# A change to a kernel

A Trainium2 kernel in raw Bass. Each change is traced through the code before it is run; then its result is given, and at the end why.

## The inputs

The reference program's inputs, by name, type and shape:

~~~text
L0_attn_x3d: float32 [16, 256, 128]
L0_attn_nu_log: float32 [32]
L0_attn_theta_log: float32 [32]
L0_attn_B_re: float32 [32, 128]
L0_attn_B_im: float32 [32, 128]
L0_attn_C_re: float32 [128, 32]
L0_attn_C_im: float32 [128, 32]
L0_attn_D_mat: float32 [128, 128]
L0_attn_W1: float32 [128, 512]
L0_attn_W2: float32 [512, 128]
L0_attn_res_logit: float32 []
L0_ffn_Wg: float32 [128, 8]
L0_ffn_W1: float32 [8, 128, 512]
L0_ffn_b1: float32 [8, 512]
L0_ffn_W2: float32 [8, 512, 128]
L0_ffn_b2: float32 [8, 128]
~~~

## The kernel

This version passes the check below. Parts that the changes do not touch are left out, as marked.

~~~python
from contextlib import ExitStack
import concourse.bass as bass
from concourse import mybir
P = 128
F32 = mybir.dt.float32
F32R = mybir.dt.float32r
U32 = mybir.dt.uint32
I32 = mybir.dt.int32
ALU = mybir.AluOpType
ACT = mybir.ActivationFunctionType
AX_X = mybir.AxisListType.X
D = 128
NS = 32
H = 512
HB = H // P
E = 8
CHUNK = 512
QT = CHUNK // P
ROW = D + 2
EPS = 1e-5
ROUND = 1.5 * 2.0**23
# ... lines 22 to 32 stand in the diff
    if isinstance(value, int) and value <= 0:
        return
    eng.wait_ge(sem, value)
def build(nc, x, nu_log, theta_log, B_re, B_im, C_re, C_im, D_mat, W1, W2, res_logit,
          Wg, FW1, fb1, FW2, fb2, out):
    NSEQ, S, _ = x.shape
    T = NSEQ * S
    NCH = T // CHUNK
    NT = T // P
    assert sum(PARTS) == NCH
    tiles = [QT * n for n in PARTS]
    slots = [(2 * n * P + E * (SLOTS - 1)) // SLOTS for n in tiles]
    tile0 = [0, tiles[0]]
    slot0 = [0, slots[0]]
    MT = sum(slots)
    MMAX = max(slots)
    NTP = max(tiles)
    starts = [0, PARTS[0]]
# ... lines 51 to 53 left out
    with ctx:
        def sb(name, shape, dt=F32):
            return ctx.enter_context(nc.sbuf_tensor(name, shape, dt))
        def sem(name):
            return ctx.enter_context(nc.semaphore(name))
# ... lines 59 to 61 left out
        XT_PS, BU_PS, Y_PS, Z_PS, R_PS, LG_PS = bank[0], bank[1], bank[2], bank[5], bank[6], bank[7]
        H_PS = [bank[3], bank[4]]
        XTB_PS, ZB_PS, YB_PS = bank[0], [bank[1], bank[2]], [bank[5], bank[6]]
        ident = sb("ident", [P, P])
        ones = sb("ones", [P, P])
        before = sb("before", [P, P])
        rev = sb("rev", [P, E])
        tok = sb("tok", [P, NT])
        dump = sb("dump", [P, MT * SQ])
        jio = sb("jio", [P, MMAX])
        restart = sb("restart", [P, E * NTP])
        zeros = sb("zeros", [P, 4 * ROW])
# ... lines 74 to 80 left out
        exps = sb("exps", [P, 4])
        negnu = sb("negnu", [P, 1])
        decay = sb("decay", [P, 1])
        om = sb("om", [P, 1])
# ... lines 85 to 91 stand in the diff
        tin = sb("tin", [P, S])
        rdec = sb("rdec", [P, 2, S])
        sgl = sb("sgl", [P, 4])
        ball, dm = early[:, 0:P], early[:, P:2 * P]
        cc = early[:, 2 * P:4 * P].rearrange("p (a n) -> p a n", a=2)
        cre, cim = early[:, 4 * P:4 * P + NS], early[:, 4 * P + NS:4 * P + 2 * NS]
# ... lines 98 to 104 left out
        fst = late[:, 2 * CHUNK:4 * CHUNK].rearrange("p (a h) -> p a h", a=2)
# ... lines 106 to 108 left out
        work = sb("work", [P, max(YO * SLOTS, 11 * CHUNK)])
        pt, ut, qc, qs = (work[:, n * CHUNK:(n + 1) * CHUNK] for n in range(4))
        xr = work[:, 4 * CHUNK:6 * CHUNK].rearrange("p (k q d) -> p k q d", k=2, q=QT)
        xt32 = work[:, 6 * CHUNK:9 * CHUNK].rearrange("p (k n) -> p k n", k=3)
        aw_st = work[:, 9 * CHUNK:11 * CHUNK].rearrange("p (a h) -> p a h", a=2)
        yo = work[:, 0:YO * SLOTS].rearrange("p (m q d) -> p m q d", m=YO, q=SQ)
# ... lines 115 to 123 left out
        rstd = sb("rstd", [P, NT])
        nmr = sb("nmr", [P, QT])
        rows = sb("rows", [P, 2, NT, ROW])
        bst = rows[0:E, 0].rearrange("p t r -> p (t r)")[:, 0:H + D]
        lg = sb("lg", [P, NT, E])
        m12 = sb("m12", [P, 2, NTP])
        s12 = sb("s12", [P, 2, NTP])
        n = NTP * E
        oh = late[:, 0:2 * n].rearrange("p (k t e) -> p k t e", k=2, e=E)
        lg2, dst = (late[:, i * n:(i + 1) * n].rearrange("p (t e) -> p t e", e=E) for i in (2, 3))
        hits, incl = (late[:, i * n:(i + 1) * n] for i in (4, 5))
        eq, sc = (early[:, i * n:(i + 1) * n].rearrange("p (t e) -> p t e", e=E) for i in range(2))
        dk = sb("dk", [P, 2, NTP])
        slot_i = sb("slot_i", [P, 2, NT], U32)
        xin, xex = (early[:, 2 * n + i * NTP * (E + 1):2 * n + (i + 1) * NTP * (E + 1)] for i in range(2))
        den = sb("den", [P, NTP])
        rden = sb("rden", [P, NTP])
        cnt = sb("cnt", [P, 8, E])
        at = 2 * n + 2 * NTP * (E + 1)
        cmp = early[:, at:at + MMAX * E].rearrange("p (m e) -> p m e", e=E)
        ej = sb("ej", [P, MMAX])
        ej7 = sb("ej7", [P, MMAX])
# ... lines 146 to 152 stand in the diff
        wslot = sb("wslot", [P, MT * SQ])
        dest = sb("dest", [P, MT * SQ], U32)
        sent = rows[:, 1].rearrange("p t r -> p (t r)")
        def y01(c):
            place, at = (sent, c) if c < PARTS[0] else (work, c - PARTS[0])
            return place[:, 2 * at * CHUNK:2 * (at + 1) * CHUNK].rearrange("p (a n) -> p a n", a=2)
        r3, res = (late[:, n * 2 * CHUNK:(n + 1) * 2 * CHUNK].rearrange("p (k q d) -> p k q d", k=2, q=QT) for n in range(2))
        f_st6 = early[:, 0:12 * QT].rearrange("p (k q n) -> p k q n", k=2, q=QT)
        f_mv = early[:, 12 * QT:16 * QT].rearrange("p (k q n) -> p k q n", k=2, q=QT)
        f_var, f_nmean, f_rstd, f_nmr = (early[:, n * QT:(n + 2) * QT].rearrange("p (k q) -> p k q", k=2) for n in range(16, 24, 2))
        SUM_PS = ZB_PS
        names = """zero_ready const_ready par_loaded b_loaded aw_loaded
            exps_ready negnu_ready decay_ready om_ready gam_ready dve_link pool_link ones_ready sig_exp cs_ready
            tables_ready ball_ready cc_ready setup_t setup_sb w_ready wgm_ready wgc_ready fw_hi fw_lo
            xT_ready xt_sb x_hi x_lo bu_ready p_ready u_ready q_ready y_ready y_hi y_lo
            pre_a h_act hh_ready hl_ready z_ready r_ready st_ready mv_ready ve_ready rstd_ready nmr_ready
            rt_ready row0_ready row1_ready lg_ready lg_sb
# ... lines 170 to 181 stand in the diff
        def fw_src(n):
            return FW1[n] if n < E else FW2[n - E].rearrange("(c p) d -> p c d", p=P)
        def fw_stage(n):
            return fst[:, n % 2, :]
# ... lines 186 to 194 left out
        def _(sp):
            def over_states(src):
                return bass.AP(tensor=src.tensor, offset=0, ap=[[0, 4], [1, NS], [1, 1]])
            sp.dma_start(logs[:, 0:1], over_states(theta_log)).then_inc(sm["par_loaded"], 16)
            sp.dma_start(logs[:, 1:2], over_states(nu_log)).then_inc(sm["par_loaded"], 16)
            sp.dma_start(logs[:, 2:3], bass.AP(tensor=res_logit.tensor, offset=0, ap=[[0, P], [1, 1]])).then_inc(sm["par_loaded"], 16)
            for k in range(4):
                sp.dma_start(ball[k * NS:(k + 1) * NS, :], B_re if k in (0, 3) else B_im).then_inc(sm["b_loaded"], 16)
            sp.dma_start(xr[:, 0], x_t[0]).then_inc(xr_loaded[0], 16)
            sp.dma_start(cre[:], C_re).then_inc(sm["b_loaded"], 16)
            sp.dma_start(cim[:], C_im).then_inc(sm["b_loaded"], 16)
            sp.dma_start(dm[:], D_mat).then_inc(sm["b_loaded"], 16)
            sp.dma_start(xr[:, 1], x_t[1]).then_inc(xr_loaded[1], 16)
            sp.dma_start(aw_st[:, 0, :], W1).then_inc(sm["aw_loaded"], 16)
            sp.dma_start(aw_st[:, 1, :].rearrange("p (c d) -> p c d", c=HB),
                         W2.rearrange("(c p) d -> p c d", p=P)).then_inc(sm["aw_loaded"], 16)
            sp.dma_start(wg[:], Wg).then_inc(sm["bias_loaded"], 16)
            sp.dma_start(bst[:, 0:H], fb1).then_inc(sm["bias_loaded"], 16)
            sp.dma_start(bst[:, H:H + D], fb2).then_inc(sm["bias_loaded"], 16)
            def weights(n):
                wait(sp, sm["fw_lo"], n - 1)
                sp.dma_start(fw_stage_in(n), fw_src(n)).then_inc(fst_loaded[n % 2], 16)
            for n in range(2):
                weights(n)
            blocks = MT * SQ // 4
            sp.wait_ge(sm["zero_ready"], 1)
            padding = slots_d.rearrange("(p a b) r -> p a (b r)", p=P, b=4)
            def x_load(c):
                sp.wait_ge(sm["xT_ready"], c - 1)
                sp.dma_start(xr[:, c % 2], x_t[c]).then_inc(xr_loaded[c % 2], 16)
            x_load(2)
            x_load(3)
            for c in range(NCH):
                if c < PADS:
# ... lines 229 to 235 stand in the diff
            sp.wait_ge(sm["fw_lo"], NFW)
            def load(g, k):
                wait(sp, sm["xTb_ready"], g - 1)
                wait(sp, sm["meta_ready"], g - 1)
                sp.dma_start(xb[:, k], slots_d[bass.ds(g * SLOTS, SLOTS), :].rearrange("(q p) r -> p q r", p=P)).then_inc(xb_loaded[k], 16)
            def loads(a, b):
# ... lines 242 to 244 left out
                with sp.Fori(0, (b - a) // 2) as i:
                    for k in range(2):
                        load(2 * i + (a + k), (a + k) % 2)
            sp.wait_ge(sm["dispatched0"], 16 * 2 * tiles[0])
            load(0, 0)
            load(1, 1)
            loads(2, slot0[1])
            sp.wait_ge(sm["dispatched1"], 16 * 2 * tiles[1])
            loads(slot0[1], MT)
            def results(c):
# ... lines 255 to 264 stand in the diff
                sp.wait_ge(sm["f_res"], c + 1)
                sp.dma_start(out_t[c], res[:, c % 2]).then_inc(stored[c % 2], 16)
            for k in range(2):
                sp.wait_ge(stored[k], 16 * (NCH // 2))
            sp.wait_ge(sm["prefilled"], 16 * PADS)
        @block.gpsimd
        def _(pool):
# ... lines 272 to 276 left out
            pool.iota(steps[:], [[1, S]], base=0, channel_multiplier=0, allow_small_or_imprecise_dtypes=True).then_inc(sm["const_ready"], 1)
# ... lines 278 to 281 left out
            pool.tensor_tensor(negnu[:], exps[:, 1:2], minus[:, 0:1], ALU.mult).then_inc(sm["negnu_ready"], 1)
# ... lines 283 to 288 left out
            pool.tensor_tensor(exps[:, 2:3], logs[:, 2:3], minus[:, 0:1], ALU.mult).then_inc(sm["pool_link"], 1)
# ... lines 290 to 293 left out
            pool.memset(restart[:], 1.0).then_inc(sm["pool_link"], 1)
# ... lines 295 to 299 left out
            pool.iota(rev[:], [[-1, E]], base=E, channel_multiplier=0, allow_small_or_imprecise_dtypes=True)
            pool.iota(tok[:], [[P, NT]], base=0, channel_multiplier=1, allow_small_or_imprecise_dtypes=True)
            pool.iota(dump[:], [[P, MT * SQ]], base=2 * T, channel_multiplier=1, allow_small_or_imprecise_dtypes=True)
            pool.iota(jio[:], [[1, MMAX]], base=0, channel_multiplier=0, allow_small_or_imprecise_dtypes=True)
            pool.memset(restart[:, :].rearrange("p (e t) -> p e t", e=E)[:, :, 0:1], 0.0).then_inc(sm["const_ready"], 1)
            def weights(n):
# ... lines 306 to 308 left out
                pool.tensor_tensor(fw_dst(n, 1), fw_stage(n), fw_dst(n, 0).bitcast(F32), ALU.subtract).then_inc(sm["fw_lo"], 1)
            def norm(c):
                pool.wait_ge(sm["mv_ready"], QT * (c + 1))
                wait(pool, sm["row0_ready"], c)
                pool.tensor_tensor(var_e[:], mv[:, :, 1], epss[:, 0:4], ALU.add).then_inc(sm["ve_ready"], 1)
                pool.tensor_tensor(nmean[:], mv[:, :, 0], minus[:], ALU.mult)
                pool.wait_ge(sm["ve_ready"], c + 1)
                pool.tensor_tensor(rstd[:, QT * c:QT * (c + 1)], var_e[:], mhalves[:], ALU.pow).then_inc(sm["rstd_ready"], 1)
                pool.wait_ge(sm["rstd_ready"], c + 1)
                pool.tensor_tensor(nmr[:], nmean[:], rstd[:, QT * c:QT * (c + 1)], ALU.mult).then_inc(sm["nmr_ready"], 1)
            def dispatch(p, i):
# ... lines 320 to 344 stand in the diff
            pool.wait_ge(sm["route_ready"], 2)
# ... lines 346 to 354 stand in the diff
                pool.tensor_tensor(f_var[:, k], f_mv[:, k, :, 1], epss[:, 4:8], ALU.add).then_inc(sm["f_ve"], 1)
                pool.tensor_tensor(f_nmean[:, k], f_mv[:, k, :, 0], minus[:], ALU.mult)
                pool.wait_ge(sm["f_ve"], c + 1)
                pool.tensor_tensor(f_rstd[:, k], f_var[:, k], mhalves[:], ALU.pow).then_inc(sm["f_rstd"], 1)
                pool.wait_ge(sm["f_rstd"], c + 1)
                pool.tensor_tensor(f_nmr[:, k], f_nmean[:, k], f_rstd[:, k], ALU.mult).then_inc(sm["f_nmr"], 1)
            for c in range(NCH):
                final_norm(c, c % 2)
        @block.scalar
        def _(act):
# ... lines 365 to 368 left out
            def rows_of(c):
                act.wait_ge(sm["nmr_ready"], c + 1)
                for q in range(QT):
                    i = QT * c + q
                    last = act.activation(rows[:, 0, i, 0:D], R_PS[:, q * D:(q + 1) * D], ACT.Identity, bias=nmr[:, q:q + 1], scale=rstd[:, i:i + 1])
                last.then_inc(sm["row0_ready"], 1)
                act.wait_ge(sm["row0_ready"], c + 1)
                act.copy(rows[:, 1, QT * c:QT * (c + 1), 0:D], rows[:, 0, QT * c:QT * (c + 1), 0:D]).then_inc(sm["row1_ready"], 1)
# ... lines 377 to 380 left out
            def x_high(g, k):
                act.wait_ge(sm["xTb_ready"], g + 1)
                wait(act, sm["preb_ready"], HB * (g - 1))
                act.copy(xbt_h[k], XTB_PS[:, 0:SLOTS]).then_inc(sm["xb_hi"], 1)
# ... lines 385 to 401 left out
            def softmax_exp(p):
                act.wait_ge(sm["xin_ready"], p + 1)
                n = tiles[p] * (E + 1)
                act.activation(xex[:, 0:n], xin[:, 0:n], ACT.Exp).then_inc(sm["xex_ready"], 1)
# ... lines 406 to 423 left out
            def evacuate(g, k):
                act.wait_ge(sm["zb_ready"], HB * (g + 1))
                wait(act, sm["yT_ready"], g)
                act.activation(yt[:, 0:SLOTS], ZB_PS[k][:, 0:SLOTS], ACT.Identity,
                               bias=buse[:, k, HB:HB + 1]).then_inc(sm["yt_ready"], 1)
            def step(g, k, now, prev, nxt, far):
                if prev and not now:
                    evacuate(g - 1, 1 - k)
                if now:
                    act.wait_ge(sm["w2use_ready"], g + 1)
                    for b in range(HB):
                        act.wait_ge(sm["preb_ready"], HB * g + (b + 1))
                        wait(act, sm["hbl_ready"], HB * g + (b - 1))
                        act.activation(h32[:, b % 2, 0:SLOTS], H_PS[b % 2][:, 0:SLOTS], ACT.Gelu,
                                       bias=buse[:, k, b:b + 1]).then_inc(sm["gelu_b"], 1)
                        if b % 2 == 0:
                            act.wait_ge(sm["gelu_b"], HB * g + (b + 1))
                            wait(act, sm["zb_ready"], HB * g + (b + 1 - HB))
                            act.copy(ht_h[b], h32[:, b % 2, 0:SLOTS]).then_inc(sm["hbh_ready"], 1)
# ... lines 443 to 446 left out
                if prev:
                    act.wait_ge(sm["yT_ready"], g)
                    act.wait_ge(sm["meta_ready"], g)
                    for q in range(SQ):
                        i = (g - 1) * SQ + q
                        w = wslot[:, i:i + 1] if isinstance(i, int) else wslot[:, bass.ds(i, 1)]
                        last = act.activation(row_of_yo(g - 1, q), YB_PS[1 - k][:, q * D:(q + 1) * D], ACT.Copy, scale=w)
                    last.then_inc(sm["yo_ready"], 1)
            def row_of_yo(g, q):
                if isinstance(g, int):
                    return yo[:, g % YO, q, :]
                return yo[:, bass.ds(g % YO, 1), q, :].rearrange("p a d -> p (a d)")
# ... lines 459 to 470 stand in the diff
                for q in range(QT):
                    last = act.activation(res[:, k, q, :], r3[:, k, q, :], ACT.Identity, bias=f_nmr[:, k, q:q + 1], scale=f_rstd[:, k, q:q + 1])
                last.then_inc(sm["f_res"], 1)
            for c in range(NCH):
                final_apply(c, c % 2)
        @block.vector
        def _(dve):
            chain = [0]
            def link(ins):
                chain[0] += 1
                ins.then_inc(sm["dve_link"], 1)
                dve.wait_ge(sm["dve_link"], chain[0])
            dve.wait_ge(sm["exps_ready"], 1)
            link(dve.tensor_scalar(turn[:, 0:1], exps[:, 0:1], 0.15915494309189535, None, ALU.mult))
            link(dve.tensor_scalar(turn[:, 1:2], turn[:, 0:1], ROUND, -ROUND, ALU.add, ALU.add))
            link(dve.tensor_tensor(turn[:, 0:1], turn[:, 0:1], turn[:, 1:2], ALU.subtract))
            link(dve.tensor_scalar(turn[:, 2:3], turn[:, 0:1], ROUND15, -ROUND15, ALU.add, ALU.add))
            link(dve.tensor_tensor(turn[:, 3:4], turn[:, 0:1], turn[:, 2:3], ALU.subtract))
            dve.wait_ge(sm["decay_ready"], 1)
            link(dve.tensor_tensor(om[:], decay[:], decay[:], ALU.mult))
            dve.tensor_scalar(om[:], om[:], -1.0, 1.0, ALU.mult, ALU.add).then_inc(sm["om_ready"], 1)
            dve.wait_ge(sm["const_ready"], 1)
            link(dve.tensor_scalar(ph[:, 0, :], steps[:], turn[:, 2:3], None, ALU.mult))
# ... lines 494 to 498 left out
            dve.tensor_tensor(ph[:, :, :], ph2[:, :, :], cs[:, :, :], ALU.subtract).then_inc(sm["tables_ready"], 1)
# ... lines 500 to 506 left out
            dve.tensor_tensor(dt_l[:], Z_PS[:, P:2 * P], dt_h[:].bitcast(F32), ALU.subtract).then_inc(sm["setup_sb"], 1)
# ... lines 508 to 511 left out
            dve.tensor_tensor(w2_l, aw_st[:, 1, :], w2_h.bitcast(F32), ALU.subtract).then_inc(sm["w_ready"], 1)
# ... lines 513 to 525 left out
            def x_split(c):
# ... lines 527 to 530 left out
                dve.tensor_tensor(xt_l[:, c % 2, :], xt32[:, c % 3, :], xt_h[:, c % 2, :].bitcast(F32), ALU.subtract).then_inc(sm["x_lo"], 1)
            def turn_in(c):
                dve.wait_ge(sm["bu_ready"], c + 1)
                dve.tensor_tensor(two(pt), two(BU_PS[:, :]), both(tin[:, :]), ALU.mult).then_inc(sm["p_ready"], 1)
                dve.wait_ge(sm["p_ready"], c + 1)
                dve.tensor_tensor_scan(ut, rdec[:, :, :].rearrange("p a s -> p (a s)"), pt, 0.0, ALU.mult, ALU.add).then_inc(sm["u_ready"], 1)
            def turn_back(c, n):
                dve.wait_ge(sm["u_ready"], c + 1)
                wait(dve, sm["y_ready"], c)
                dve.tensor_tensor(two((qc, qs)[n]), two(ut), both(cs[:, n, :]), ALU.mult).then_inc(sm["q_ready"], 1)
            def hidden_low(c, b):
                dve.wait_ge(sm["hh_ready"], HB * c + b + 1)
                dve.tensor_tensor(h_l[:, b, :], h32[:, b % 2, :], h_h[:, b, :].bitcast(F32), ALU.subtract).then_inc(sm["hl_ready"], 1)
            def stats(c):
                dve.wait_ge(sm["rt_ready"], c + 1)
                for q in range(QT):
                    dve.bn_stats(st6[:, q, :], R_PS[:, q * D:(q + 1) * D]).then_inc(sm["st_ready"], 1)
# ... lines 548 to 552 left out
            def logits(c):
                dve.wait_ge(sm["lg_ready"], c + 1)
                dve.tensor_copy(lg[:, QT * c:QT * (c + 1), :].rearrange("p q e -> p (q e)"), LG_PS[:, 0:QT * E]).then_inc(sm["lg_sb"], 1)
            def y_low(c):
                dve.wait_ge(sm["y_hi"], c + 1)
                dve.tensor_tensor(y_l[:], Y_PS[:], y_h[:].bitcast(F32), ALU.subtract).then_inc(sm["y_lo"], 1)
# ... lines 559 to 564 stand in the diff
                hidden_low(c, 1)
                if c + 2 < NCH:
                    x_split(c + 2)
                hidden_low(c, 2)
# ... lines 569 to 574 stand in the diff
                    y_low(c + 1)
                dve.wait_ge(sm["z_ready"], HB * (c + 1))
                wait(dve, sm["rt_ready"], c)
                dve.scalar_tensor_tensor(out=rt[:], in0=Z_PS[:], scalar=sgl[:, 2:3], in1=xt32[:, c % 3, :],
                                         op0=ALU.mult, op1=ALU.add).then_inc(sm["r_ready"], 1)
                if c == NCH - 1:
                    meta(0, 0)
                    x_low(0, 0)
# ... lines 583 to 618 stand in the diff
                link(dve.tensor_scalar(cnt[:, 1, :], cnt[:, 7, :], 1.0 / SLOTS, (SLOTS - 1) / 2 / SLOTS, ALU.mult, ALU.add))
                link(dve.tensor_scalar(cnt[:, 2, :], cnt[:, 1, :], ROUND, -ROUND, ALU.add, ALU.add))
# ... lines 621 to 646 stand in the diff
            turn_back(0, 1)
            x_split(1)
            dve.wait_ge(sm["wgm_ready"], 1)
            dve.scalar_tensor_tensor(out=wgc[:], in0=LG_PS[:, 0:E], scalar=-1.0 / D, in1=wg[:], op0=ALU.mult, op1=ALU.add).then_inc(sm["wgc_ready"], 1)
# ... lines 651 to 655 left out
            def experts_of(g, n):
                at = expert[0:1, g:g + n] if isinstance(g, int) else expert[0:1, bass.ds(g, n)]
                return nc.values_load_multi_w_load_instructions(at, engines=[mybir.EngineType.DVE], min_val=0, max_val=E - 1)[1]
# ... lines 659 to 664 left out
            def weights2(g, k, e):
                wait(dve, sm["zb_ready"], HB * (g - 1))
                part_of_weights(k, e, 1)
                wait(dve, sm["yt_ready"], g - 1)
                dve.tensor_copy(buse[:, k, :], fbias[:, bass.ds(e, 1), :].rearrange("p a b -> p (a b)")).then_inc(sm["w2use_ready"], 1)
            def meta(g, k):
# ... lines 671 to 673 left out
                dve.tensor_tensor(cut(dest), xb[:, k, :, D], cut(dump), ALU.add)
                dve.tensor_copy(cut(wslot), xb[:, k, :, D + 1]).then_inc(sm["meta_ready"], 1)
            def x_low(g, k):
                dve.wait_ge(sm["xb_hi"], g + 1)
                dve.tensor_tensor(xbt_l[k], XTB_PS[:, 0:SLOTS], xbt_h[k].bitcast(F32), ALU.subtract).then_inc(sm["xb_lo"], 1)
            def step(g, k, now, prev, nxt, far):
                if now:
                    for b in range(HB):
                        if b % 2:
                            dve.wait_ge(sm["gelu_b"], HB * g + (b + 1))
                            wait(dve, sm["zb_ready"], HB * g + (b + 1 - HB))
                            dve.tensor_copy(ht_h[b], h32[:, b % 2, 0:SLOTS]).then_inc(sm["hbh1_ready"], 1)
# ... lines 686 to 688 left out
                        dve.tensor_tensor(ht_l[b], h32[:, b % 2, 0:SLOTS], ht_h[b].bitcast(F32), ALU.subtract).then_inc(sm["hbl_ready"], 1)
# ... lines 690 to 692 left out
                            x_low(g + 1, 1 - k)
                            weights2(g + 1, 1 - k, e[0])
                            meta(g + 1, 1 - k)
                        if b == 3 and far:
# ... lines 697 to 705 stand in the diff
            weights1(1, 1, e[1])
            def last_stats():
# ... lines 708 to 714 stand in the diff
                x1 = rows[:, 0, QT * c:QT * (c + 1), 0:D]
                dve.tensor_tensor(r3[:, k], SUM_PS[k][:, :].rearrange("p (q d) -> p q d", q=QT), x1, ALU.add).then_inc(sm["f_r"], 1)
                dve.wait_ge(sm["f_r"], c + 1)
                for q in range(QT):
# ... lines 719 to 723 left out
            for c in range(NCH):
                final(c, c % 2)
        @block.tensor
        def _(pe):
# ... lines 728 to 735 left out
            def products(out_, wh, wl, xh, xl, start, stop):
# ... lines 737 to 739 left out
            def x_transposed(c):
                pe.wait_ge(xr_loaded[c % 2], 16 * (c // 2 + 1))
                wait(pe, sm["xt_sb"], c)
                for q in range(QT):
                    last = pe.transpose(XT_PS[:, q * P:(q + 1) * P], xr[:, c % 2, q, :], ident[:])
                last.then_inc(sm["xT_ready"], 1)
# ... lines 746 to 749 left out
            def logits(c):
                pe.wait_ge(sm["r_ready"], c + 1)
                wait(pe, sm["lg_sb"], c)
                if c == PARTS[0] + 1:
                    pe.wait_ge(sm["rank_sb"], 1)
                for q in range(QT):
                    last = mm(LG_PS[:, q * E:(q + 1) * E], rt[:, q * P:(q + 1) * P], wgc[:], start=True, stop=True)
                last.then_inc(sm["lg_ready"], 1)
            def r_transposed(c):
                wait(pe, sm["row0_ready"], c)
                for q in range(QT):
                    last = pe.transpose(R_PS[:, q * D:(q + 1) * D], rt[:, q * P:(q + 1) * P], ident[:])
                last.then_inc(sm["rt_ready"], 1)
# ... lines 763 to 768 left out
            def chunk(c):
                pe.wait_ge(sm["y_lo"], c + 1)
                for b in range(HB):
                    wait(pe, sm["h_act"], HB * c + b - 1)
                    products(H_PS[b % 2][:], w1_h[:, b * P:(b + 1) * P], w1_l[:, b * P:(b + 1) * P], y_h[:], y_l[:],
# ... lines 774 to 779 stand in the diff
                    if b == 2 and c >= 1:
                        logits(c - 1)
                if c + 1 < NCH:
                    outputs(c + 1)
                wait(pe, sm["r_ready"], c)
                for b in range(HB):
                    if b == 2 and c + 2 < NCH:
                        inputs(c + 2)
                    if b == 3 and c == NCH - 1:
# ... lines 789 to 792 left out
                    products(Z_PS[:], w2_h[:, b * D:(b + 1) * D], w2_l[:, b * D:(b + 1) * D], h_h[:, b, :], h_l[:, b, :],
                             b == 0, b == HB - 1).then_inc(sm["z_ready"], 1)
            def ranks(p):
                pe.wait_ge(sm["const_ready"], 4)
                pe.wait_ge(sm["hits_ready"], p + 1)
                mm(LG_PS[:, 0:E], before[:], cnt[:, 0, :], start=True, stop=True)
                mm(LG_PS[:, E:2 * E], ones[:], cnt[:, 0, :], start=True, stop=True).then_inc(sm["rank_ready"], 1)
# ... lines 800 to 806 left out
            for b in range(HB + 1):
                last = pe.transpose(H_PS[0][:, b * E:(b + 1) * E], bst[:, b * P:(b + 1) * P], ident[0:E, 0:E])
            last.then_inc(sm["biasT_ready"], 1)
# ... lines 810 to 814 left out
            def xt(g, k):
                wait_loaded(pe, g, k)
                wait(pe, sm["xb_lo"], g)
                for q in range(SQ):
                    last = pe.transpose(XTB_PS[:, q * P:(q + 1) * P], xb[:, k, q, 0:D], ident[:])
                last.then_inc(sm["xTb_ready"], 1)
            def hidden(g, k, b):
                wait(pe, sm["gelu_b"], HB * g + (b - 1))
                products(H_PS[b % 2][:, 0:SLOTS], wuse[k][:, 0, b * P:(b + 1) * P], wuse[k][:, 1, b * P:(b + 1) * P],
                         xbt_h[k], xbt_l[k], True, True).then_inc(sm["preb_ready"], 1)
            def step(g, k, now, prev, nxt, far):
# ... lines 826 to 828 left out
                if prev:
                    pe.wait_ge(sm["yt_ready"], g)
                    wait(pe, sm["yo_ready"], g - 2)
                    for q in range(SQ):
                        last = pe.transpose(YB_PS[1 - k][:, q * D:(q + 1) * D], yt[:, q * P:(q + 1) * P], ident[:])
                    last.then_inc(sm["yT_ready"], 1)
                if now:
                    pe.wait_ge(sm["w2use_ready"], g + 1)
                    for b in range(HB):
# ... lines 838 to 840 left out
                            hidden(g + 1, 1 - k, 0)
                            hidden(g + 1, 1 - k, 1)
                        if b == 3 and far:
                            xt(g + 2, k)
# ... lines 845 to 853 stand in the diff
            pe.wait_ge(sm["xb_lo"], 1)
            hidden(0, 0, 0)
            hidden(0, 0, 1)
            xt(1, 1)
# ... lines 858 to 864 stand in the diff
                mm(SUM_PS[k][:], ident[:], y01(c)[:, 0], start=True, stop=False)
                mm(SUM_PS[k][:], ident[:], y01(c)[:, 1], start=False, stop=True).then_inc(sm["f_sum"], 1)
            for c in range(NCH):
                final_sum(c, c % 2)
def walk(eng, M, step, cuts):
    def one(g):
# ... lines 871 to 878 stand in the diff
        if a in cuts:
            cuts[a]()
        if b - a >= 2:
            with eng.Fori(0, (b - a) // 2) as i:
                for k in range(2):
                    step(2 * i + (a + k), (a + k) % 2, True, True, True, True)
        if (b - a) % 2:
            step(b - 1, (b - 1) % 2, True, True, True, True)
    one(M - 2)
    one(M - 1)
    one(M)
# ... lines 890 to 911 left out
~~~

## The check

Each version is built for the chip and then run in the instruction-level simulator with its race detector on. The run must end, and the outputs must be finite and agree with the reference within bounds. A version can fail by a data race, a semaphore race, a deadlock, NaN or inf, wrong values, a read of memory that it has not written, or a refusal by the build. The simulator fills memory that was never written with NaN and refuses most reads of bytes that still belong to an earlier tile. The race detector takes semaphore waits and drains, with what follows from them, as order. Queue order serves between TensorE's matmuls and transposes, except in the row-tile case below; on another engine it does not order a compute instruction's write after an earlier compute instruction's read, whatever the distance. It also counts as data races, when nothing orders them, two engines on one PSUM bank and 32-partition quadrant, reads included; two matmuls from different row tiles of one tiling mode into one bank and quadrant; and two Pool instructions in which different Q7 cores both read or both write the same 16 partitions, the cores being counted from each operand's start partition. A wait on an engine's compute instruction covers its earlier compute instructions. Most reads of SBUF or PSUM bytes last written under another tensor's name are refused, padding included.

## Change 1, to the kernel above

~~~diff
--- before.py
+++ after.py
@@ -22,11 +22,11 @@
 ROUND15 = 1.5 * 2.0**8
 TWO_PI = 6.283185
 BIG = 3.0e38
-PARTS = (3, 5)
+PARTS = (2, 6)
 SQ = 3
 SLOTS = SQ * P
 ROUTE1 = 2
-PIECES = 4
+PIECES = (0, 6, 10, 13, 16)
 PADS = 6
 YO = 21
 def wait(eng, sem, value):
@@ -85,7 +85,7 @@
         gam = sb("gam", [P, 1])
         turn = sb("turn", [P, 4])
         late = sb("late", [P, 4 * CHUNK])
-        early = sb("early", [P, 4 * P + 2 * NS + S + 2 * E])
+        early = sb("early", [P, max(4 * P + 2 * NS + S, 2 * NTP * (2 * E + 1) + MMAX * E)])
         steps = early[:, 4 * P + 2 * NS:4 * P + 2 * NS + S]
         ph, ph2 = (late[:, n * CHUNK:(n + 1) * CHUNK].rearrange("p (a s) -> p a s", a=2) for n in range(2))
         cs = sb("cs", [P, 2, S])
@@ -146,7 +146,7 @@
         expert = sb("expert", [P, MT], I32)
         ht_h = [h_h[:, b, 0:SLOTS] for b in range(HB)]
         ht_l = [h_l[:, b, 0:SLOTS] for b in range(HB)]
-        xb = late[:, 2 * CHUNK:2 * CHUNK + 2 * SQ * ROW].rearrange("p (k q r) -> p k q r", k=2, q=SQ)
+        xb = late[:, 4 * CHUNK - 2 * SQ * ROW:].rearrange("p (k q r) -> p k q r", k=2, q=SQ)
         xbt_h = [xt_h[:, k, 0:SLOTS] for k in range(2)]
         xbt_l = [xt_l[:, k, 0:SLOTS] for k in range(2)]
         yt = rt
@@ -170,12 +170,16 @@
             hits_ready rank_ready rank_sb xin_ready xex_ready route_ready
             dispatched0 dispatched1 prefilled bias_loaded biasT_ready fbias_ready
             xTb_ready meta_ready w1use_ready w2use_ready xb_hi xb_lo preb_ready gelu_b hbh_ready hbh1_ready hbl_ready
-            zb_ready yt_ready yT_ready yo_ready returned0 returned1
+            zb_ready yt_ready yT_ready yo_ready
             f_sum f_r f_st f_mv f_ve f_rstd f_nmr f_res""".split()
         sm = {n: sem(n) for n in names}
         xr_loaded = [sem(f"xr_loaded{i}") for i in range(2)]
         fst_loaded = [sem(f"fst_loaded{i}") for i in range(2)]
         xb_loaded = [sem(f"xb_loaded{i}") for i in range(2)]
+        kept = MT - YO
+        GROUP = kept // 3
+        assert kept % 3 == 0 and slots[0] <= kept
+        returned = [sem(f"returned{i}") for i in range(4)]
         y01_loaded = [sem(f"y01_loaded{i}") for i in range(NCH)]
         stored = [sem(f"stored{i}") for i in range(2)]
         NFW = 2 * E
@@ -229,7 +233,7 @@
                     a, b = blocks * c // PADS, blocks * (c + 1) // PADS
                     sp.dma_start(padding[:, a:b], zeros[:, :].rearrange("p (a n) -> p a n", a=1).to_broadcast([P, b - a, 4 * ROW])
                                  ).then_inc(sm["prefilled"], 16)
-                for n in range(min(PIECES * c + 2, NFW), min(PIECES * (c + 1) + 2, NFW)):
+                for n in range(*(min(m + 2, NFW) for m in PIECES[c:c + 2]) if c + 1 < len(PIECES) else (0,)):
                     weights(n)
                 if c + 4 < NCH:
                     x_load(c + 4)
@@ -255,10 +259,11 @@
                 src = results_d[0:2 * T, :].rearrange("(a c q p) d -> c a p q d", a=2, q=QT, p=P)[c]
                 for a in range(2):
                     sp.dma_start(y01(c)[:, a].rearrange("p (q d) -> p q d", q=QT), src[a]).then_inc(y01_loaded[c], 16)
-            sp.wait_ge(sm["returned0"], 16 * SQ * slots[0])
+            for i in range(3):
+                sp.wait_ge(returned[i], 16 * SQ * GROUP)
             for c in range(PARTS[0]):
                 results(c)
-            sp.wait_ge(sm["returned1"], 16 * SQ * slots[1])
+            sp.wait_ge(returned[3], 16 * SQ * YO)
             for c in range(PARTS[0], NCH):
                 results(c)
             for c in range(NCH):
@@ -320,25 +325,24 @@
                 for k in range(2):
                     pool.indirect_dma_start(out=slots_d, out_offset=bass.IndirectOffsetOnAxis(ap=slot_i[:, k, i:i + 1], axis=0),
                                             in_=rows[:, k, i, :], in_offset=None).then_inc(sm[f"dispatched{p}"], 16)
-            def send_back(p, j):
-                g = slot0[p] + j
+            def send_back(g):
                 pool.wait_ge(sm["yo_ready"], g + 1)
                 for q in range(SQ):
                     pool.indirect_dma_start(out=results_d, out_offset=bass.IndirectOffsetOnAxis(ap=dest[:, SQ * g + q:SQ * g + q + 1], axis=0),
-                                            in_=yo[:, g % YO, q, :], in_offset=None).then_inc(sm[f"returned{p}"], 16)
-            routed = PARTS[0] + 1
+                                            in_=yo[:, g % YO, q, :], in_offset=None).then_inc(returned[min(g // GROUP, 3)], 16)
+            routed = PARTS[0] + 2
             first = 0
             for c in range(NCH + 2):
                 if c >= 2:
                     norm(c - 2)
-                for n in range(min(PIECES * c, NFW), min(PIECES * (c + 1), NFW)):
+                for n in range(*PIECES[c:c + 2] if c + 1 < len(PIECES) else (0,)):
                     weights(n)
                 if c > routed:
                     if c == routed + 1:
                         pool.wait_ge(sm["prefilled"], 16 * PADS)
                         pool.wait_ge(sm["route_ready"], 1)
                         pool.wait_ge(sm["row1_ready"], PARTS[0])
-                    last = tiles[0] * (c - routed) // (NCH - 1 - routed) if c < NCH - 1 else tiles[0]
+                    last = min(tiles[0] * (c - routed) // 2, tiles[0])
                     for i in range(first, last):
                         dispatch(0, i)
                     first = last
@@ -346,9 +350,8 @@
             pool.wait_ge(sm["row1_ready"], NCH)
             for i in range(tile0[1], NT):
                 dispatch(1, i)
-            for p in range(2):
-                for j in range(slots[p]):
-                    send_back(p, j)
+            for g in range(MT):
+                send_back(g)
             def final_norm(c, k):
                 pool.wait_ge(sm["f_mv"], QT * c + QT)
                 wait(pool, sm["f_res"], c - 1)
@@ -459,12 +462,13 @@
             def rows_before_last():
                 rows_of(NCH - 2)
                 act.wait_ge(sm["rt_ready"], NCH)
-            def last_rows():
-                rows_of(NCH - 1)
+            def second_exp():
                 softmax_exp(1)
                 act.preload_act_table_set("gelu_and_others")
-            walk(act, MT, step, {1: rows_before_last, ROUTE1: last_rows,
-                                 YO + 1: lambda: act.wait_ge(sm["returned0"], 16 * SQ * slots[0])})
+            def sent_back(i):
+                return lambda: act.wait_ge(returned[i], 16 * SQ * GROUP)
+            walk(act, MT, step, {1: rows_before_last, ROUTE1: lambda: rows_of(NCH - 1), ROUTE1 + 2: second_exp,
+                                 **{YO + 1 + GROUP * i: sent_back(i) for i in range(3)}})
             def final_apply(c, k):
                 act.wait_ge(sm["f_nmr"], c + 1)
                 wait(act, stored[k], 8 * (c - k))
@@ -559,6 +563,8 @@
             def chunk(c):
                 if c + 1 < NCH:
                     turn_back(c + 1, 0)
+                if c == PARTS[0] + 2:
+                    route_ranks(0)
                 hidden_low(c, 0)
                 if c + 1 < NCH:
                     turn_back(c + 1, 1)
@@ -569,6 +575,12 @@
                 if c >= 1:
                     logits(c - 1)
                 hidden_low(c, 3)
+                if c == PARTS[0]:
+                    route_choice(0, 0)
+                if c == PARTS[0] + 1:
+                    route_hits(0)
+                if c == PARTS[0] + 2:
+                    route_slots(0)
                 if c + 2 < NCH:
                     turn_in(c + 2)
                 if c + 1 < NCH:
@@ -583,36 +595,44 @@
                 if c >= 1:
                     stats(c - 1)
                     aggregate(c - 1)
-            def route(p):
-                n, t0, M, g0 = tiles[p], tile0[p], slots[p], slot0[p]
+                if c == PARTS[0]:
+                    route_choice(0, 1)
+                if c == PARTS[0] + 2:
+                    route_weights(0)
+            def over_e(t, n):
+                return t.rearrange("p (n a) -> p n a", a=1).to_broadcast([P, n, E])
+            def route_choice(p, k):
+                n, t0 = tiles[p], tile0[p]
                 lgp = lg[:, t0:t0 + n, :]
-                dve.wait_ge(sm["lg_sb"], starts[p] + PARTS[p])
+                if k == 0:
+                    dve.wait_ge(sm["lg_sb"], starts[p] + PARTS[p])
+                    src = lgp
+                else:
+                    src = lg2[:, 0:n, :]
+                    link(dve.scalar_tensor_tensor(out=src, in0=oh[:, 0, 0:n, :], scalar=-BIG, in1=lgp, op0=ALU.mult, op1=ALU.add))
+                link(dve.tensor_reduce(m12[:, k, 0:n], src, AX_X, ALU.max))
+                link(dve.tensor_tensor(eq[:, 0:n, :], src, over_e(m12[:, k, 0:n], n), ALU.is_equal))
+                link(dve.tensor_tensor(sc[:, 0:n, :], eq[:, 0:n, :], rev[:, :].rearrange("p (a e) -> p a e", a=1).to_broadcast([P, n, E]), ALU.mult))
+                link(dve.tensor_reduce(s12[:, k, 0:n], sc[:, 0:n, :], AX_X, ALU.max))
+                link(dve.tensor_tensor(oh[:, k, 0:n, :], sc[:, 0:n, :], over_e(s12[:, k, 0:n], n), ALU.is_equal))
+            def route_hits(p):
+                n, t0 = tiles[p], tile0[p]
+                hv, iv = hits[:, 0:E * n], incl[:, 0:E * n]
+                link(dve.tensor_tensor(hv.rearrange("p (e t) -> p t e", e=E), oh[:, 0, 0:n, :], oh[:, 1, 0:n, :], ALU.add))
+                rs = restart[:]
+                if n != NTP:
+                    rs = cmp[:, :, :].rearrange("p a b -> p (a b)")[:, 0:E * n]
+                    link(dve.tensor_copy(rs.rearrange("p (e t) -> p e t", e=E), restart[:, :].rearrange("p (e t) -> p e t", e=E)[:, :, 0:n]))
+                xl = xin[:, 0:n * E].rearrange("p (n e) -> p n e", e=E)
+                x2 = xin[:, n * E:n * (E + 1)]
+                link(dve.tensor_tensor_scan(iv, rs, hv, 0.0, ALU.mult, ALU.add))
+                dve.tensor_copy(cnt[:, 0, :], iv.rearrange("p (e t) -> p e t", e=E)[:, :, n - 1]).then_inc(sm["hits_ready"], 1)
+                dve.tensor_tensor(xl, lg[:, t0:t0 + n, :], over_e(m12[:, 0, 0:n], n), ALU.subtract)
+                link(dve.tensor_tensor(x2, m12[:, 1, 0:n], m12[:, 0, 0:n], ALU.subtract))
                 dve.wait_ge(sm["rstd_ready"], starts[p] + PARTS[p])
-                def over_e(t):
-                    return t.rearrange("p (n a) -> p n a", a=1).to_broadcast([P, n, E])
-                link(dve.tensor_tensor(lgp, lgp, over_e(rstd[:, t0:t0 + n]), ALU.mult))
-                for k in range(2):
-                    src = lgp if k == 0 else lg2[:, 0:n, :]
-                    link(dve.tensor_reduce(m12[:, k, 0:n], src, AX_X, ALU.max))
-                    link(dve.tensor_tensor(eq[:, 0:n, :], src, over_e(m12[:, k, 0:n]), ALU.is_equal))
-                    link(dve.tensor_tensor(sc[:, 0:n, :], eq[:, 0:n, :], rev[:, :].rearrange("p (a e) -> p a e", a=1).to_broadcast([P, n, E]), ALU.mult))
-                    link(dve.tensor_reduce(s12[:, k, 0:n], sc[:, 0:n, :], AX_X, ALU.max))
-                    link(dve.tensor_tensor(oh[:, k, 0:n, :], sc[:, 0:n, :], over_e(s12[:, k, 0:n]), ALU.is_equal))
-                    if k == 0:
-                        link(dve.scalar_tensor_tensor(out=lg2[:, 0:n, :], in0=oh[:, 0, 0:n, :], scalar=-BIG, in1=lgp, op0=ALU.mult, op1=ALU.add))
-                hv = hits[:, 0:E * n]
-                iv = incl[:, 0:E * n]
-                link(dve.tensor_tensor(hv.rearrange("p (e t) -> p t e", e=E), oh[:, 0, 0:n, :], oh[:, 1, 0:n, :], ALU.add))
-                if n != NTP:
-                    rs = restart[:, :].rearrange("p (e t) -> p e t", e=E)[:, :, 0:n]
-                    link(dve.tensor_copy(cmp[:, :, :].rearrange("p a b -> p (a b)")[:, 0:E * n].rearrange("p (e t) -> p e t", e=E), rs))
-                    rsv = cmp[:, :, :].rearrange("p a b -> p (a b)")[:, 0:E * n]
-                else:
-                    rsv = restart[:]
-                link(dve.tensor_tensor_scan(iv, rsv, hv, 0.0, ALU.mult, ALU.add))
-                dve.tensor_copy(cnt[:, 0, :], iv.rearrange("p (e t) -> p e t", e=E)[:, :, n - 1]).then_inc(sm["hits_ready"], 1)
-                dve.tensor_tensor(xin[:, 0:n * E].rearrange("p (n e) -> p n e", e=E), lgp, over_e(m12[:, 0, 0:n]), ALU.subtract)
-                dve.tensor_tensor(xin[:, n * E:n * (E + 1)], m12[:, 1, 0:n], m12[:, 0, 0:n], ALU.subtract).then_inc(sm["xin_ready"], 1)
+                dve.tensor_tensor(xl, xl, over_e(rstd[:, t0:t0 + n], n), ALU.mult)
+                dve.tensor_tensor(x2, x2, rstd[:, t0:t0 + n], ALU.mult).then_inc(sm["xin_ready"], 1)
+            def route_ranks(p):
                 dve.wait_ge(sm["rank_ready"], p + 1)
                 dve.tensor_copy(cnt[:, 6:8, :].rearrange("p a e -> p (a e)"), LG_PS[:, 0:2 * E]).then_inc(sm["rank_sb"], 1)
                 dve.wait_ge(sm["rank_sb"], p + 1)
@@ -621,26 +641,33 @@
                 link(dve.tensor_tensor_scan(cnt[:, 3, :], ones[:, 0:E], cnt[:, 2, :], 0.0, ALU.mult, ALU.add))
                 link(dve.tensor_tensor(cnt[:, 4, :], cnt[:, 3, :], cnt[:, 2, :], ALU.subtract))
                 link(dve.scalar_tensor_tensor(out=cnt[:, 5, :], in0=cnt[:, 4, :], scalar=float(SLOTS), in1=cnt[:, 6, :], op0=ALU.mult, op1=ALU.add))
-                link(dve.tensor_tensor(dst[:, 0:n, :], iv.rearrange("p (e t) -> p t e", e=E),
+            def route_slots(p):
+                n, t0 = tiles[p], tile0[p]
+                off = slot0[p] * SLOTS - 1
+                link(dve.tensor_tensor(dst[:, 0:n, :], incl[:, 0:E * n].rearrange("p (e t) -> p t e", e=E),
                                        cnt[:, 5:6, :].to_broadcast([P, n, E]), ALU.add))
-                off = g0 * SLOTS - 1
+                dve.tensor_tensor(eq[:, 0:n, :], oh[:, 0, 0:n, :], dst[:, 0:n, :], ALU.mult)
+                link(dve.tensor_tensor(sc[:, 0:n, :], oh[:, 1, 0:n, :], dst[:, 0:n, :], ALU.mult))
+                dve.tensor_reduce(dk[:, 0, 0:n], eq[:, 0:n, :], AX_X, ALU.add)
+                link(dve.tensor_reduce(dk[:, 1, 0:n], sc[:, 0:n, :], AX_X, ALU.add))
+                dve.tensor_scalar(slot_i[:, :, t0:t0 + n], dk[:, :, 0:n], float(off), None, ALU.add)
                 for k in range(2):
-                    link(dve.tensor_tensor(sc[:, 0:n, :], oh[:, k, 0:n, :], dst[:, 0:n, :], ALU.mult))
-                    link(dve.tensor_reduce(dk[:, k, 0:n], sc[:, 0:n, :], AX_X, ALU.add))
-                    dve.tensor_scalar(slot_i[:, k, t0:t0 + n], dk[:, k, 0:n], float(off), None, ALU.add)
-                    link(dve.scalar_tensor_tensor(out=s12[:, k, 0:n], in0=dk[:, k, 0:n], scalar=-1.0, in1=tok[:, t0:t0 + n], op0=ALU.mult, op1=ALU.add))
+                    ins = dve.scalar_tensor_tensor(out=s12[:, k, 0:n], in0=dk[:, k, 0:n], scalar=-1.0, in1=tok[:, t0:t0 + n], op0=ALU.mult, op1=ALU.add)
+                link(ins)
+                for k in range(2):
                     dve.tensor_scalar(rows[:, k, t0:t0 + n, D], s12[:, k, 0:n], float(k * T - 2 * T - off), None, ALU.add)
+            def route_weights(p):
+                n, t0, M, g0 = tiles[p], tile0[p], slots[p], slot0[p]
                 dve.wait_ge(sm["xex_ready"], p + 1)
-                link(dve.tensor_reduce(den[:, 0:n], xex[:, 0:n * E].rearrange("p (n e) -> p n e", e=E), AX_X, ALU.add))
-                link(dve.reciprocal(rden[:, 0:n], den[:, 0:n]))
-                dve.tensor_copy(rows[:, 0, t0:t0 + n, D + 1], rden[:, 0:n])
-                link(dve.tensor_tensor(rows[:, 1, t0:t0 + n, D + 1], xex[:, n * E:n * (E + 1)], rden[:, 0:n], ALU.mult))
+                dve.tensor_reduce(den[:, 0:n], xex[:, 0:n * E].rearrange("p (n e) -> p n e", e=E), AX_X, ALU.add)
                 link(dve.tensor_tensor(cmp[:, 0:M, :], jio[:, 0:M].rearrange("p (m a) -> p m a", a=1).to_broadcast([P, M, E]),
                                        cnt[:, 3:4, :].to_broadcast([P, M, E]), ALU.is_ge))
+                dve.reciprocal(rden[:, 0:n], den[:, 0:n])
                 link(dve.tensor_reduce(ej[:, 0:M], cmp[:, 0:M, :], AX_X, ALU.add))
+                dve.tensor_copy(rows[:, 0, t0:t0 + n, D + 1], rden[:, 0:n])
+                dve.tensor_tensor(rows[:, 1, t0:t0 + n, D + 1], xex[:, n * E:n * (E + 1)], rden[:, 0:n], ALU.mult)
                 link(dve.tensor_scalar(ej7[:, 0:M], ej[:, 0:M], float(E - 1), None, ALU.min))
                 dve.tensor_copy(expert[:, g0:g0 + M], ej7[:, 0:M]).then_inc(sm["route_ready"], 1)
-                dve.wait_ge(sm["route_ready"], p + 1)
             x_split(0)
             turn_in(0)
             turn_back(0, 0)
@@ -697,9 +724,9 @@
                             weights1(g + 2, k, e[1])
             for c in range(NCH):
                 chunk(c)
-                if c == PARTS[0] + 1:
-                    route(0)
+                if c == NCH - 2:
                     dve.wait_ge(sm["fw_lo"], NFW)
+                    dve.wait_ge(sm["route_ready"], 1)
                     e = experts_of(0, 2)
                     weights1(0, 0, e[0])
                     weights2(0, 0, e[0])
@@ -708,7 +735,17 @@
                 stats(NCH - 1)
                 logits(NCH - 1)
                 aggregate(NCH - 1)
-            walk(dve, MT, step, {1: last_stats, ROUTE1: lambda: route(1)})
+            def second_choices():
+                route_choice(1, 0)
+                route_choice(1, 1)
+            def second_slots():
+                route_ranks(1)
+                route_slots(1)
+            def second_weights():
+                route_weights(1)
+                dve.wait_ge(sm["route_ready"], 2)
+            walk(dve, MT, step, {1: last_stats, ROUTE1: second_choices, ROUTE1 + 1: lambda: route_hits(1),
+                                 ROUTE1 + 2: second_slots, ROUTE1 + 3: second_weights})
             def final(c, k):
                 dve.wait_ge(sm["f_sum"], c + 1)
                 wait(dve, sm["f_res"], c - 1)
@@ -774,6 +811,7 @@
                              True, True).then_inc(sm["pre_a"], 1)
                     if b == 1:
                         if c == PARTS[0] + 2:
+                            pe.wait_ge(sm["lg_sb"], c - 1)
                             ranks(0)
                         if c + 2 < NCH:
                             x_transposed(c + 2)
@@ -845,9 +883,6 @@
                         pe.wait_ge(sm["hbl_ready"], HB * g + (b + 1))
                         products(ZB_PS[k][:, 0:SLOTS], wuse[k][:, 2, b * D:(b + 1) * D], wuse[k][:, 3, b * D:(b + 1) * D],
                                  ht_h[b], ht_l[b], b == 0, b == HB - 1).then_inc(sm["zb_ready"], 1)
-            def last_ranks():
-                pe.wait_ge(sm["row0_ready"], NCH)
-                ranks(1)
             for c in range(NCH):
                 chunk(c)
             pe.wait_ge(sm["w1use_ready"], 1)
@@ -858,7 +893,8 @@
             def last_logits():
                 logits(NCH - 1)
                 r_transposed(NCH - 1)
-            walk(pe, MT, step, {1: last_logits, ROUTE1: last_ranks})
+            walk(pe, MT, step, {1: last_logits, ROUTE1: lambda: pe.wait_ge(sm["row0_ready"], NCH),
+                                ROUTE1 + 2: lambda: ranks(1)})
             def final_sum(c, k):
                 pe.wait_ge(y01_loaded[c], 32)
                 wait(pe, sm["f_r"], c - 1)
@@ -871,8 +907,8 @@
         if g in cuts:
             cuts[g]()
         step(g, g % 2, g < M, g >= 1, g + 1 < M, g + 2 < M)
-    first = 3
-    at = [first] + sorted(g for g in cuts if g >= first) + [M - 2]
+    first = ROUTE1 + 3
+    at = sorted({first, *(g for g in cuts if g > first), M - 2})
     for g in range(first):
         one(g)
     for a, b in zip(at, at[1:]):
~~~

### Trace

1. Hunks in order.
 - Constants: `PARTS` (3,5)→(2,6); `PIECES` becomes cumulative cuts.
 - `early` is resized; `xb` moves to the end of `late`.
 - `returned0/1` become `returned[0..3]`, with `kept` and `GROUP`.
 - SP: weight ranges and `returned` waits.
 - Pool: `send_back(g)`, `routed`, dispatch ranges.
 - Act: cuts at 1, 2, 4 and three `sent_back` cuts.
 - DVE: `route` is split into choice/hits/ranks/slots/weights, spread over chunks 2 to 4 and cuts 2 to 5; `experts_of` moves to chunk 6.
 - PE: a `lg_sb` wait before `ranks(0)`; `ranks(1)` at cut 4.
 - `walk`: `first` = 5.

2. Sizes. NCH=8, `tiles`=[8,24], `slots`=[(2048+3064)//384, (6144+3064)//384]=[13,23], MT=36, MMAX=23, NTP=24. `kept`=15 and `GROUP`=5, so the assert holds (13≤15). MT was 36 before too (15+21). Growth is about 1 KB a partition; the total cannot be formed.

3. `early`. `rearrange("p (a s)", a=2)` of 512 columns gives S=256. eq/sc take 0..384, xin 384..600, xex 600..816, cmp 816..1000. The new size is max(832, 816+184)=1000, an exact fit. steps (576..832) and the setup matrices lie underneath; by chunk 2, DVE's setup reads are linked, and PE's are covered by its later increments.

4. `late`. With n=192: oh 0..384, lg2 ..576, dst ..768, hits ..960, incl 960..1152. fst is 1024..2048. Does incl hit a weight stage still in use? Part 0 uses `incl[:, 0:E * n]`, 64 columns, 960..1024, which just misses fst. Part 1 uses 960..1152 after `dve.wait_ge(sm["fw_lo"], NFW)` in chunk 6. xb starts at 2048-780=1268, above 1152, and SP loads it only after `fw_lo` 16. No clash.

5. Weight ranges. The star covers the whole conditional, so c≥4 gives `range(0)`. Pool does 0-5, 6-9, 10-12, 13-15; SP loads 0,1 then 2-7, 8-11, 12-14, 15. SP's `weights(7)` needs fw_lo 6, from Pool's c=0; `weights(11)` needs 10, from c=1; `weights(14)` needs 13, from c=2; `weights(15)` needs 14, inside c=3. Pool's weight 8 follows `x_load(4)`, which needs xT_ready 3 from PE chunk 0; weight 12 follows `x_load(5)`, xT_ready 4 from chunk 1. Neither needs a later norm. Norm(0) then runs in Pool's c=2, before DVE's `stats(1)` path needs row0_ready 1. No cycle.

6. The moved read of `rev`. The old route waited on `rstd_ready` before reading it, which covered Pool's iota. The new `route_choice(0, 0)` in chunk 2 waits only on `lg_sb`. Is the iota ordered before it? SP's `x_load(4)` follows `weights(2..7)`, whose waits reach fw_lo 6; Pool issues those after the iotas and the `restart` memset. PE's `x_transposed(4)` in chunk 2 at b==1 waits for that load (`xr_loaded[0]` 48), before `logits(1)` at b==2. DVE's `logits(1)` waits `lg_ready` 2 and stands before `route_choice(0, 0)`. The chain is complete, and also serves `restart`, `tok` and `jio`.

7. Choice and hits. Every dependent DVE pair has a link or a wait between. Choosing on unscaled logits keeps the order if rstd is positive, and xin is multiplied by rstd afterwards, so the softmax input is unchanged in meaning. `route_hits(0)` in chunk 3 waits `rstd_ready` 2: Pool's norm(1) at c=3 needs stats(1) from DVE chunk 2. Available. `rs` for n=8 is cmp[0:64], written before the scan under a link; part 1 has n==NTP and uses `restart`.

8. `ranks(0)`. DVE's `route_ranks(0)` in chunk 4 waits `rank_ready` 1 before `hidden_low(4, 0)`. PE must reach chunk 4, b==1: y_lo 5 comes from DVE chunk 3, and h_act 16 is chunk 3's. `hits_ready` 1 came in chunk 3, and `lg_sb` 3 from `logits(2)` in chunk 3. No deadlock. LG_PS: the copy of logits(2) precedes the ranks; PE's `logits(3)` waits `rank_sb` 1 since `PARTS[0] + 1` is 3. The bank is guarded on both sides.

9. Slots and weights. eq is unlinked, but the linked sc after it covers it; dk[0] likewise under dk[1]; the two s12 writes under `link(ins)`. In `route_weights`, den is covered by the cmp link, rden by the ej link. `route_ready` comes last and covers the unlinked writes of slot_i and rows. The `xex_ready` wait ends chunk 4; the call of `softmax_exp(0)` is in lines left out. The old route blocked on it before chunk `PARTS[0]+2`, and the new one blocks later with xin earlier, so Act needs nothing more from DVE.

10. Part 0 dispatch. routed=4: c=5 sends tiles 0-3, c=6 sends 4-7, c=7 none. Pool waits route_ready 1 (DVE chunk 4), prefilled 96 and row1_ready 2. Norm(3) and norm(4) come from DVE chunks 4 and 5. SP's `dispatched0` 256 is met before DVE's `meta(0, 0)` in chunk 7. `experts_of(0, 2)` follows the `route_ready` wait.

11. `walk`. `one` covers 0..4; Act's points are [5,22,27,32,34]; DVE and PE have [5,34]. DVE's cut 5 runs through `if a in cuts`. Part 1: hits at DVE cut 3; PE cut 4 waits `hits_ready` 2; DVE cut 4 waits `rank_ready` 2, which needs PE through step 3, whose inputs DVE's step 3 has produced. Act's cut 4 waits `xin_ready` 2 from DVE cut 3; DVE cut 5 waits `xex_ready` 2. No cycle. LG_PS's last logits copy precedes `hits_ready` 2. The `row0_ready` wait for R_PS's bank stays at PE cut 2. Slot tile 13 is first needed at PE step 11, well after cut 5.

12. `yo` reuse. Act writes g-1 in step g. Step 22 reuses slot 0; steps 22-26 overwrite tiles 0-4 (`returned[0]`), 27-31 tiles 5-9, 32-36 tiles 10-14. Each cut lands on its boundary. `returned[i]` totals 16·3·5=240, and `returned[3]` 16·3·21=1008: every wait takes the full count, as the Trainium skill's DMA page asks, since a smaller count does not show which bytes landed.

13. Results. Part 0 occupies tiles 0-12, covered by the first three waits. `y01(0..1)` fills 2048 of rows[:,1]'s 4160 columns after `dispatched1`; `y01(2..7)` fills 6144 of work's 8064 after all four counts, so no outgoing read remains.

14. Weighing. No fault is found. The riskiest access is `rev` in chunk 2 without the old `rstd_ready` wait; SP's `fw_lo` waits before `x_load(4)`, and PE's wait for that load ahead of `logits(1)`, close it. What remains open is the left-out views of `late` and the SBUF total. The forecast is a pass.

Verdict before the run: it passes the check (chance of passing: 85 in 100).

### Result

The version passed the check.

## Why change 1 passed

A near version failed with a data race:

~~~text
RaceCondition: Single-core race (core 0)
WRITE(rows) without proper synchronization with prior op READ(rows) that updates dispatched1 to 16, but this WRITE only waited on dispatched1 >= 0. The prior op is SDMA packets on SWDGE queue 0 (qPoolDynamic) engines 0,1,2,3,4,5,6,7,8,9,10,11,12,13,14,15 (#16 on engine 0).
Prior Instruction I-449 :  PL DMACopy out=[dt.float32@slots_d_set:[[130, 13824], [1, 130]]] in=[dt.float32@rows_set+1040:[[8320, 128], [1, 130]], dt.uint32@slot_i_set+8:[[64, 128], [1, 1]], R[Pool_last_index_447]] queue=qPoolDynamic mode=Copy oob_is_err=True cce_op=AluOpType.bypass single_packet=False ant_dge_precooked=False  update:S[dispatched1]+=16
[cut]
~~~

From that version to this one (the hunks that bear on the fault; 6 others are left out):

~~~diff
--- before.py
+++ after.py
@@ -904,5 +909,5 @@
         step(g, g % 2, g < M, g >= 1, g + 1 < M, g + 2 < M)
     first = ROUTE1 + 3
-    at = [first] + sorted(g for g in cuts if g >= first) + [M - 2]
+    at = sorted({first, *(g for g in cuts if g > first), M - 2})
     for g in range(first):
         one(g)
~~~

The change puts `second_weights` at `ROUTE1 + 3`, which is 5, and sets `first = ROUTE1 + 3`, also 5. That coincidence is the weak place. What keeps it right is `at = sorted({first, *(g for g in cuts if g > first), M - 2})`: the set gives DVE [5, 34], so `cuts[5]()` runs once.

The near version had `at = [first] + sorted(g for g in cuts if g >= first) + [M - 2]`, which gives DVE [5, 5, 34]. The pair (5, 5) runs no step, but `if a in cuts` fires for it and again for (5, 34), so `route_weights(1)` is issued twice. The first call raises `route_ready` to 2, which releases Pool's `dispatch(1, i)`. The second call writes `rows[:, 0, t0:t0 + n, D + 1]` again, with no wait on `dispatched1`.

This fits the message. I-449 reads rows at offset 1040 = 8·130, tile 8, the first tile of part 1, with k = 0. The write "only waited on dispatched1 >= 0". The printed part of the message does not name the writer; among the printed writes of `rows`, only those of the second `route_weights(1)` are left unordered after that read.

The rule comes from the code and the message: a write must be ordered after a DMA's earlier read, and DVE has no such wait. In the kernel before the change `first` was 3 and no cut stood at 3, so the old list held no duplicate.

On a chip. No chip run of this version is shown, and a pass in the simulator leaves that open.

The trace in hindsight. Step 11 decided the case: its points [5, 34] for DVE are right and give one call of `second_weights`. It did not ask whether 5 could occur twice, though `first` and a cut now coincide, so it reached the value without naming the risk. Step 14 ranked the `rev` read highest; that chain holds, but the near version broke elsewhere.

Recounts agree: 13 and 23 slot tiles, `early` 1000, `xb` at 1268, `returned` 240 and 1008, dispatches 0-3 and 4-7.

Step 3's PE setup reads and step 9's call of `softmax_exp(0)` rested on left-out lines. The pass settles, in the check, the open doubts about the other `late` views and the space total.

To carry over. When a change moves a callback onto the boundary where a loop-splitting helper starts, write out the list of split points and check that no point occurs twice, since an empty interval still runs its callback.
